# A change to a kernel

A Trainium2 kernel in raw Bass. Each change is traced through the code before it is run; then its result is given, and at the end why.

## The inputs

From the reference program:

~~~python
kernel_name = 'mk_adaln_d2_jaxref_r8_111f4b'
~~~

The reference program's inputs, by name, type and shape:

~~~text
L0_attn_x: float32 [8, 512, 128]
L0_attn_w_qkv: float32 [128, 384]
L0_attn_b_qkv: float32 [384]
L0_attn_w_proj: float32 [128, 128]
L0_attn_b_proj: float32 [128]
L0_ffn_W1: float32 [8, 256, 128]
L0_ffn_b1: float32 [8, 256]
L0_ffn_W2: float32 [8, 128, 256]
L0_ffn_b2: float32 [8, 128]
L0_ffn_Wg: float32 [8, 128]
L0_ffn_bg: float32 [8]
L0_c: float32 [8, 128]
L0_wmod: float32 [128, 768]
L1_attn_Wq: float32 [128, 768]
L1_attn_Wk: float32 [128, 768]
L1_attn_Wv: float32 [128, 1536]
L1_attn_Wg: float32 [128, 1536]
L1_attn_Wo: float32 [1536, 128]
L1_attn_conv_q: float32 [768, 4]
L1_attn_conv_k: float32 [768, 4]
L1_attn_conv_v: float32 [1536, 4]
L1_attn_Wgk: float32 [128, 12]
L1_attn_Wb: float32 [128, 12]
L1_attn_b_b: float32 [12]
L1_attn_A_log: float32 [12]
L1_attn_dt_bias: float32 [12]
L1_attn_g_norm_weight: float32 [128]
L1_ffn_router_w: float32 [128, 8]
L1_ffn_w1: float32 [128, 512]
L1_ffn_b1: float32 [512]
L1_ffn_w2: float32 [512, 128]
L1_ffn_b2: float32 [128]
L1_c: float32 [8, 128]
L1_wmod: float32 [128, 768]
~~~

## The kernel

This version passes the check below. Parts that the changes do not touch are left out, as marked.

~~~python
from contextlib import ExitStack
import concourse.bass as bass
from concourse import mybir
F32 = mybir.dt.float32
BF16 = mybir.dt.bfloat16
U32 = mybir.dt.uint32
ALU = mybir.AluOpType
ACT = mybir.ActivationFunctionType
AX = mybir.AxisListType
P = 128
MASKED = -1.0e30
ENTER, LEAVE = (0, 3), 4
EXP_LN = "natural_log_exp_and_others"
# ... lines 14 to 20 stand in the diff
    "moe_ps": 8, "moe_acc": 8, "gb_ps": 1, "gb_z": 1, "gb_e": 1, "gk_ready": 1, "z_ps": 24, "tap0": 24, "taps": 24, "taps_added": 24,
    "qkv_t": 24, "vt_ps": 12, "v_tok": 12, "gm_ready": 4, "small_ps": 1, "kt_ps": 8, "qt_ps": 8, "dec_ready": 1,
    "k_sq": 8, "q_sq": 8, "k_ss": 4, "q_ss": 4, "k_norm": 4, "q_norm": 4, "beta_ready": 4, "v_scaled": 4, "kd_ready": 4, "lower_ps": 16, "l_ps": 12,
    "dt_ready": 12, "g_ps": 12, "gd_ready": 12, "qk2_ps": 12, "pt_ready": 12,
    "bm_ready": 12, "b_out": 512, "b_in": 64, "t_ready": 4, "t_out": 128, "t_in": 1024, "x_zero": 1, "lv_ps": 64, "lv_16": 24,
    "lv_sb": 40, "ks_ps": 12, "r_ready": 12, "qs_ps": 12, "qse_ready": 12, "yd_ps": 12, "dl_ready": 12, "pd_ps": 12,
    "o_ready": 12, "su_ps": 6, "sd_ready": 3, "s_ready": 7, "gt_ps": 12, "gate_ready": 12, "osq_ready": 6,
    "ot_ready": 4, "of_ready": 4, "on_ready": 6, "og_ready": 6, "og_ps": 12, "ogt_ready": 12, "wo_ps": 4,
    "wo_done": 4, "rt_ps": 1, "rt_d": 1, "rt_e": 1, "rt_ready": 1, "f_ps": 4, "f_sb": 4, "f2_ps": 1,
}
def at(b, signal, k, ahead=0):
    return b * IN_ROW[signal.name] + ahead * IN_ROW[signal.name] + k
def wide(ap, shape):
    return ap.unsqueeze(len(ap.shape)).to_broadcast(shape)
def adaln_two_layers(nc, L0_attn_x, L0_attn_w_qkv, L0_attn_b_qkv, L0_attn_w_proj, L0_attn_b_proj, L0_ffn_W1, L0_ffn_b1,
                     L0_ffn_W2, L0_ffn_b2, L0_ffn_Wg, L0_ffn_bg, L0_c, L0_wmod, L1_attn_Wq, L1_attn_Wk, L1_attn_Wv,
                     L1_attn_Wg, L1_attn_Wo, L1_attn_conv_q, L1_attn_conv_k, L1_attn_conv_v, L1_attn_Wgk, L1_attn_Wb,
                     L1_attn_b_b, L1_attn_A_log, L1_attn_dt_bias, L1_attn_g_norm_weight, L1_ffn_router_w, L1_ffn_w1,
                     L1_ffn_b1, L1_ffn_w2, L1_ffn_b2, L1_c, L1_wmod, out):
    NB, T, D = L0_attn_x.shape
    NT = T // P
    HA, DA = 16, 8
# ... lines 43 to 48 stand in the diff
    NP = HD // 2
    NG, GH = 3, 4
    NL, LH = 2, 6
    L_16, L_SB, L_PS = 3 * NL, 5 * NL, 8 * NL
    HS = [slice(0, 8, 2), slice(1, 8, 2), slice(8, 12)]
    BEFORE = [2, 2, 3]
    BY_ROWS = [(1, 0), (0, 0), (2, 1), (0, 1), (2, 3), (0, 2), (1, 1), (0, 3), (1, 2), (2, 0), (1, 3), (2, 2)]
    FIRST, LAST = (1, 0, 2), (7, 10, 11)
    UPPER_DONE, LOWER_FROM = 4, 9
    NQK, NCV = 2 * NP, 2 * NP + HD
    FT = L1_ffn_w1.shape[1] // P
    BS = 16
    NBK = P // BS
    with ExitStack() as ctx:
        def sb(name, shape, dt=F32):
            return ctx.enter_context(nc.sbuf_tensor(name, shape, dt))
        def dram(name, shape, dt=F32):
            return nc.dram_tensor(name, shape, dt).ap()
        PS = [ctx.enter_context(nc.psum_tensor(f"bank{i}", [P, 512], F32)) for i in range(8)]
        def sig(name):
            return ctx.enter_context(nc.semaphore(name))
        ident = sb("ident", [P, P])
        ident_bf = sb("ident_bf", [P, P], BF16)
        ones = sb("ones", [P, P])
        later = sb("later", [P, P])
        upto = sb("upto", [P, P])
        mask16 = sb("mask16", [P, P])
        mask16d = sb("mask16d", [P, DK])
        mask_q = sb("mask_q", [P, P], BF16)
        mask_k = sb("mask_k", [P, GH, P], BF16)
        eye16 = sb("eye16", [NBK * HD, BS * BS])
        iota8 = sb("iota8", [P, NE])
        v_pad = sb("v_pad", [P, 32 - DA])
        eps5 = sb("eps5", [P, 1])
        eps6 = sb("eps6", [P, 1])
        wqkv = sb("wqkv", [P, 3 * D])
        wproj = sb("wproj", [P, D])
# ... lines 86 to 112 left out
        h_t = sb("h_t", [P, T])
# ... lines 114 to 118 left out
        vq = sb("vq", [P, NQK * T + NT * HD * DV])
        qk_t = vq[:, 0:NQK * T].rearrange("p (n t) -> p n t", t=T)
        v_all = vq[:, NQK * T:].rearrange("p (c h v) -> p c h v", c=NT, h=HD)
        half = HA * T // 2
        q_stack = vq[:, 0:half].bitcast(BF16).rearrange("p (h t) -> p h t", h=HA)
        k_stack = vq[:, half:2 * half].bitcast(BF16).rearrange("p (h t) -> p h t", h=HA)
        v32 = vq[:, 2 * half:2 * half + NT * HA * 32].rearrange("p (c h d) -> p c h d", c=NT, h=HA)
        o = 2 * half + NT * HA * 32
        y32 = vq[:, o:o + 4 * T].rearrange("p (g t) -> p g t", g=4)
# ... lines 128 to 142 left out
        h_0 = bm_a[:, 0:T]
# ... lines 144 to 168 left out
        fac = sb("fac", [P, 3, HD])
        acc = arena[:, 8 * HW:8 * HW + 4 * T].rearrange("p (i t) -> p i t", i=4)
        acc2 = ob_a.rearrange("p (i t) -> p i t", i=3)
        v_t = arena[:, 8 * HW + 4 * T:8 * HW + 8 * T].rearrange("p (i t) -> p i t", i=4)
        wconv = arena[:, 6 * HW:8 * HW]
        assert NCV * P <= 2 * HW
        w1t = arena[:, 8 * HW:8 * HW + NE * HT * P].rearrange("p (n m) -> p n m", m=P)
        w2t = arena[:, 8 * HW + NE * HT * P:8 * HW + 2 * NE * HT * P].rearrange("p (n m) -> p n m", m=P)
        o = 8 * HW + 2 * NE * HT * P
        hid = arena[:, o:o + 2 * HT * T].rearrange("p (i j t) -> p i j t", i=2, j=HT)
        o += 2 * HT * T
        moe = arena[:, o:o + T].rearrange("p (c d) -> p c d", c=NT)
        o += T
        p_t = arena[:, 0:4 * 10 * P].rearrange("p (i w) -> p i w", i=4)
        qkf = sb("qkf", [P, 2, T])
        rest = sb("rest", [P, T])
        qkp = sb("qkp", [P, 2, PARTS, T], BF16)
        y_tok = arena[:, 5632:5632 + T].rearrange("p (c d) -> p c d", c=NT)
        y_t = arena[:, 6144:6144 + T]
        wide_t = arena[:, 6656:6656 + T].rearrange("p (c d) -> p c d", c=NT)
        hid1 = arena[:, 0:FT * T].rearrange("p (j t) -> p j t", j=FT)
        mx = sb("mx", [P, HA, NT])
        HG = HA // 4
        mrest = sb("mrest", [P, HG * NT])
        MR = PARTS * HG * NT
        mparts = sb("mparts", [P, 2, PARTS, HG * NT], BF16)
        m_t = sb("m_t", [2 * MR, 2, P], BF16)
        rec = sb("rec", [P, HA])
        lnv = sb("lnv", [P, NT])
        comb = sb("comb", [P, NT, NE])
        comb_t = arena[0:NE, o:o + T]
        idx = sb("idx", [P, NT, 8], U32)
        qk_bounce = dram("qk_bounce", [2, PARTS, DA, HA, T], BF16)
        m_bounce = dram("m_bounce", [4, PARTS, HG * T], BF16)
        b_bounce = dram("b_bounce", [NBK, HD, BS, BS])
        t_bounce = dram("t_bounce", [2, NBK, HD, BS, BS])
        w1_bounce = dram("w1_bounce", [P, NE * HT * P])
# ... lines 206 to 211 stand in the diff
        pool_pro, dve_pro, act_pro = [ctx.enter_context(nc.semaphore(n)) for n in ("pool_pro", "dve_pro", "act_pro")]
        x_in, w_in, wc_in, gates_in = sig("x_in"), sig("w_in"), sig("wc_in"), sig("gates_in")
        v_pads = sig("v_pads")
        b2_gated, bp_gated, x_biased, lg_go = sig("b2_gated"), sig("bp_gated"), sig("x_biased"), sig("lg_go")
        xin_free, x_done, out_sent = sig("xin_free"), sig("x_done"), sig("out_sent")
        ln_var, ln_rstd, ln_xn, ln_ps, h_ready = [sig(n) for n in ("ln_var", "ln_rstd", "ln_xn", "ln_ps", "h_ready")]
        dve_step, act_step = sig("dve_step"), sig("act_step")
        qk_ps, qk_f, qk_parts, rest_made, v_ps, v_ready, stacks_in = [sig(n) for n in (
            "qk_ps", "qk_f", "qk_parts", "rest_made", "v_ps", "v_ready", "stacks_in")]
        parts_out = [sig("parts_out_q"), sig("parts_out_k")]
        s_ps, s_max, m_parts, m_ps, m_sb, m_out = [sig(n) for n in (
            "s_ps", "s_max", "m_parts", "m_ps", "m_sb", "m_out")]
        m_in = [sig("m_in_0"), sig("m_in_1"), sig("m_in_2"), sig("m_in_3")]
        st_ps, p_ready, pv_ps, y_sb, yt_ps, y_norm, y2_ps, y2_sb, proj_ps = [sig(n) for n in (
            "st_ps", "p_ready", "pv_ps", "y_sb", "yt_ps", "y_norm", "y2_ps", "y2_sb", "proj_ps")]
        lg_ps, top_d, top_e, comb_ready, ct_ps, ct_sb, b2_ps, hid_ps, hid_sb, moe_ps, moe_acc = [sig(n) for n in (
            "lg_ps", "top_d", "top_e", "comb_ready", "ct_ps", "ct_sb", "b2_ps", "hid_ps", "hid_sb", "moe_ps", "moe_acc")]
        gb_ps, gb_z, gb_e, gk_ready = [sig(n) for n in ("gb_ps", "gb_z", "gb_e", "gk_ready")]
        z_ps, tap0, taps, taps_added, qkv_t, vt_ps, v_tok = [sig(n) for n in (
            "z_ps", "tap0", "taps", "taps_added", "qkv_t", "vt_ps", "v_tok")]
        gm_ready, small_ps, kt_ps, qt_ps, dec_ready, k_sq, q_sq = [sig(n) for n in (
            "gm_ready", "small_ps", "kt_ps", "qt_ps", "dec_ready", "k_sq", "q_sq")]
        k_ss, q_ss, k_norm, q_norm, beta_ready, v_scaled, kd_ready = [sig(n) for n in (
            "k_ss", "q_ss", "k_norm", "q_norm", "beta_ready", "v_scaled", "kd_ready")]
        lower_ps = sig("lower_ps")
        l_ps, dt_ready, g_ps, gd_ready, qk2_ps, pt_ready, bm_ready = [sig(n) for n in (
            "l_ps", "dt_ready", "g_ps", "gd_ready", "qk2_ps", "pt_ready", "bm_ready")]
        b_out, b_in, t_ready, t_out, t_in = [sig(n) for n in ("b_out", "b_in", "t_ready", "t_out", "t_in")]
        x_zero, lv_ps, lv_16, lv_sb, lv_go = [sig(n) for n in ("x_zero", "lv_ps", "lv_16", "lv_sb", "lv_go")]
        ks_ps, r_ready, qs_ps, qse_ready, yd_ps, dl_ready, pd_ps, o_ready, su_ps, sd_ready, s_ready = [sig(n) for n in (
            "ks_ps", "r_ready", "qs_ps", "qse_ready", "yd_ps", "dl_ready", "pd_ps", "o_ready", "su_ps", "sd_ready", "s_ready")]
        gt_ps, gate_ready, osq_ready, ot_ready, of_ready, on_ready, og_ready, og_ps, ogt_ready, wo_ps, wo_done = [
            sig(n) for n in ("gt_ps", "gate_ready", "osq_ready", "ot_ready", "of_ready", "on_ready", "og_ready", "og_ps",
                             "ogt_ready", "wo_ps", "wo_done")]
        rt_ps, rt_d, rt_e, rt_ready, f_ps, f_sb, f2_ps = [sig(n) for n in (
            "rt_ps", "rt_d", "rt_e", "rt_ready", "f_ps", "f_sb", "f2_ps")]
        ln_bank = PS[0]
# ... lines 249 to 370 left out
        def _(pe):
            mm, tr = nc.tensor.matmul, nc.tensor.transpose
# ... lines 373 to 375 left out
            for i, (l, j) in enumerate([(l, j) for l in range(2) for j in (0, 1, 3, 4)]):
                mm(PS[0][:, i * NB:(i + 1) * NB], wmod[:, l, j, :], c_t[:, l, :], start=True, stop=True)
            for l in range(2):
                last = mm(PS[1][0:NB, l * 2 * D:(l + 1) * 2 * D].rearrange("b (j d) -> b j d", j=2), c_t[:, l, :],
# ... lines 380 to 387 left out
                if i % 4 == 3:
                    last.then_inc(prologue_ps, 1)
            pe.wait_ge(prologue_sb, 1 + 2 * NW // 4)
            def transpose_norm(b, k):
                pe.wait_ge(ln_xn, at(b, ln_xn, k + 1))
                for t in range(NT):
                    last = tr(ln_bank[:, t * P:(t + 1) * P], xn[:, t, :], ident[:, :])
                last.then_inc(ln_ps, 1)
            def enter_norm(b, ahead):
                transpose_norm(b, ENTER[ahead])
            def enter_qkv(b, ahead):
                pe.wait_ge(h_ready, at(b, h_ready, ENTER[ahead] + 1))
                if ahead:
                    pe.wait_ge(gate_ready, at(b, gate_ready, NG * (NT - 1)))
                for i in range(2):
                    mm(qk_banks[i][:, :], wqkv[:, i * D:(i + 1) * D], h_0, start=True, stop=True).then_inc(qk_ps, 1)
                for t in range(NT):
                    last = mm(v_bank[:, t * D:(t + 1) * D], h_0[:, t * P:(t + 1) * P], wqkv[:, 2 * D:3 * D], start=True, stop=True)
                last.then_inc(v_ps, 1)
            enter_norm(0, 0)
            enter_qkv(0, 0)
            with pe.Fori(0, NB) as b:
                lowers = [0]
                def layer_norm(k):
                    transpose_norm(b, k)
                    pe.wait_ge(h_ready, at(b, h_ready, k + 1))
                def lower():
                    lowers[0] += 1
                    return at(b, lower_ps, lowers[0])
                pe.wait_ge(stacks_in, at(b, stacks_in, IN_ROW["stacks_in"]))
                pe.wait_ge(v_ready, at(b, v_ready, 1))
                pe.wait_ge(v_pads, at(b, v_pads, 1))
                def scores(h):
                    for t in range(NT):
                        n = h * NT + t
                        ps, e = score_bank(n), (t + 1) * P
                        if n >= 32:
# ... lines 425 to 431 stand in the diff
                    if g == 0:
                        pe.wait_ge(x_done, at(b, x_done, 1))
                    else:
                        pe.wait_ge(m_sb, at(b, m_sb, g))
                    tr(max_bank[0:2 * MR, 0:P // 2].bitcast(BF16), mparts[:, :, :, :].rearrange("p i n m -> p (i n m)"), ident_bf[:, :]).then_inc(m_ps, 1)
                def scores_t(h):
                    if h % HG == 0:
                        pe.wait_ge(m_in[h // HG], at(b, m_in[h // HG], 16))
                    lots = [[0], [1], [2, 3]]
                    for i, lot in enumerate(lots):
                        ps, c0 = score_t_bank(h, i), 0
                        if h >= 11:
                            pe.wait_ge(p_ready, at(b, p_ready, 3 * (h - 2) + i + 1))
                        elif h == 10:
                            pe.wait_ge(s_max, at(b, s_max, HA * NT))
                        elif 1 <= h < 10:
# ... lines 448 to 454 stand in the diff
                        last.then_inc(st_ps, 1)
                def weigh(pair):
                    if pair % 2 == 0 and pair:
                        pe.wait_ge(y_sb, at(b, y_sb, pair // 2))
                    pe.wait_ge(p_ready, at(b, p_ready, 6 * pair + 6))
                    c0 = 0
                    for j in range(NT):
                        n = T - j * P
                        for h in (2 * pair, 2 * pair + 1):
                            r = 32 * (h % 4)
                            last = mm(y_bank[r:r + 32, j * P:T], v32[:, j, h, :], p_t[:, h % 4, c0:c0 + n],
                                      start=(j == 0), stop=(j == NT - 1))
                        c0 += n
                    last.then_inc(pv_ps, 1)
                LAG = 8
                for h in range(LAG):
                    scores(h)
                    if h == 5:
                        move_maxima(0)
                for h in range(HA):
                    if h + LAG < HA:
                        scores(h + LAG)
                    scores_t(h)
                    if h in (1, 5, 9):
                        move_maxima(h // 4 + 1)
                    if h % 2 and h > 1:
                        weigh(h // 2 - 1)
                weigh(HA // 2 - 1)
                pe.wait_ge(y_sb, at(b, y_sb, 4))
                for t in range(NT):
                    ps = yt_banks[t]
                    for g in range(4):
                        last = tr(ps[:, g * P:(g + 1) * P], y32[:, g, t * P:(t + 1) * P], ident[:, :])
                    last.then_inc(yt_ps, 1)
                ps = y2_bank
                for t in range(NT):
                    pe.wait_ge(y_norm, at(b, y_norm, t + 1))
# ... lines 492 to 495 left out
                for t in range(NT):
                    last = mm(ps[:, t * D:(t + 1) * D], y_t[:, t * P:(t + 1) * P], wproj[:, :], start=True, stop=True)
# ... lines 498 to 500 left out
                for t in range(NT):
                    last = mm(ps[:, t * NE:(t + 1) * NE], h_t[:, t * P:(t + 1) * P], router0[:, :], start=True, stop=True)
                last.then_inc(lg_ps, 1)
                pe.wait_ge(w_in, at(b, w_in, 32))
                def expert_in(e):
                    for j in range(HT):
# ... lines 507 to 510 left out
                        mm(ps[:, :], w1t[:, n, :], h_t[:, :], start=True, stop=True).then_inc(hid_ps, 1)
                def expert_out(e):
# ... lines 513 to 516 left out
                    for t in range(NT):
                        for j in range(HT):
                            last = mm(ps[:, t * D:(t + 1) * D], hid[:, e % 2, j, t * P:(t + 1) * P], w2t[:, e * HT + j, :],
# ... lines 520 to 531 left out
                for t in range(NT):
                    last = mm(ps[:, t * D:(t + 1) * D], comb_t[0:NE, t * P:(t + 1) * P], b2e[:, :], start=True, stop=True)
# ... lines 534 to 540 left out
                for t in range(NT):
                    last = mm(ps[:, t * 2 * HD:(t + 1) * 2 * HD], h_t[:, t * P:(t + 1) * P], wgb[:, :], start=True, stop=True)
# ... lines 543 to 554 left out
                def decays():
                    pe.wait_ge(gk_ready, at(b, gk_ready, 1))
                    steps_of = gk[:, :, :].rearrange("p c h -> p (c h)")
                    for k, mask in enumerate((upto, later, ones)):
                        last = mm(dec_bank[:, k * NT * HD:(k + 1) * NT * HD], mask[:, :], steps_of, start=True, stop=True)
                    last.then_inc(small_ps, 1)
                pe.wait_ge(wc_in, at(b, wc_in, 48))
                def convolve(i):
                    tiles = lots(pe_stops)[i]
                    for n in range(tiles.start + (Z_LEAD if i else 0), min(tiles.stop + Z_LEAD, NCV)):
# ... lines 565 to 573 left out
                        mm(ps[:, :], wconv[:, n * P:(n + 1) * P], h_t[:, :], start=True, stop=True).then_inc(z_ps, 1)
# ... lines 575 to 598 left out
                def mask(c):
                    pe.wait_ge(gm_ready, at(b, gm_ready, c + 1))
                    for g in range(NG):
# ... lines 602 to 608 left out
                        mm(ps[:, :], later[:, :], gm[:, GH * g:GH * (g + 1), :].rearrange("p h w -> p (h w)"), start=True, stop=False)
                        mm(ps[:, :], ident_bf[:, :], mask_k[:, :, :].rearrange("p h w -> p (h w)"), start=False, stop=True).then_inc(l_ps, 1)
# ... lines 611 to 613 left out
                def key_products(c, banks, with_first, done, ready):
                    sl = slice(c * P, (c + 1) * P)
                    for n, (g, j) in enumerate(BY_ROWS):
# ... lines 617 to 621 left out
                        last = mm(banks[g][:, j * P:(j + 1) * P], qk_t[rows, NP + h // 2, sl], qk_t[rows, with_first + h // 2, sl],
# ... lines 623 to 640 left out
                def levels(c):
# ... lines 642 to 652 left out
                    for s in range(8):
                        for g in range(NL):
# ... lines 655 to 667 left out
                            for j in range(LH):
                                h = LH * g + j
                                o = j * DK
                                if s == 6:
                                    last = mm(ps[DK:P, o:o + DK], bms[c % 2][0:DK, h, DK:P], tw[0:DK, h, :], start=True, stop=True)
                                    continue
                                if s == 7:
                                    last = mm(ps[0:DK, o:o + DK], u64[DK:P, h, :], xw[DK:P, h, DK:P], start=True, stop=True)
                                    continue
                                for q in (0, DK) if s != 4 else (0,):
# ... lines 678 to 691 left out
                                    last = mm(out_at, lhs, rhs, start=True, stop=True)
                            last.then_inc(lv_ps, 1)
                def gate_proj(c):
                    for g in range(NG):
# ... lines 696 to 700 left out
                        mm(ps[:, :], h_t[:, c * P:(c + 1) * P], wgate[:, g * 512:(g + 1) * 512], start=True, stop=True).then_inc(gt_ps, 1)
                def scan(c):
# ... lines 703 to 711 left out
                    for name, done, banks in (("ks", ks_ps, ks_banks), ("qs", qs_ps, low_banks)):
# ... lines 713 to 715 left out
                        elif name == "qs" and c + 1 == NT:
                            pe.wait_ge(qk_f, at(b, qk_f, 2, 1))
                            pe.wait_ge(v_ready, at(b, v_ready, 1, 1))
                        for n, (g, j) in enumerate(BY_ROWS):
# ... lines 720 to 723 left out
                            last = mm(banks[g][:, j * P:(j + 1) * P], lhs, state[rows, h // 2, :], start=True, stop=True)
# ... lines 725 to 728 left out
                    for g in range(NG):
# ... lines 730 to 735 left out
                        for j, h in enumerate(range(HD)[HS[g]]):
                            last = mm(ps[:, j * P:(j + 1) * P], xw[:, h, :], rb[:, h, :], start=True, stop=True)
                        last.then_inc(yd_ps, 1)
                    if c + 1 < NT:
                        pe.wait_ge(kd_ready, at(b, kd_ready, c + 1))
                        for i, lot in enumerate((range(0, 4), range(4, NP))):
                            pe.wait_ge(dl_ready, at(b, dl_ready, NG * c + (2 if i == 0 else 3)))
                            ps = su_banks[i]
                            for n in lot:
                                for s in range(2):
                                    last = mm(ps[DK * s:DK * (s + 1), n % 4 * DV:(n % 4 + 1) * DV], kd[:, c % 2, 2 * n + s, :],
                                              dl[:, 2 * n + s, :], start=True, stop=True)
                            last.then_inc(su_ps, 1)
                    for g in range(NG):
# ... lines 750 to 753 left out
                        for j, h in enumerate(range(HD)[HS[g]]):
                            last = mm(ps[:, j * P:(j + 1) * P], pt[:, c % 2, h, :], dl[:, h, :], start=True, stop=True)
                        last.then_inc(pd_ps, 1)
                def project(c):
# ... lines 758 to 770 left out
                    for h in range(HD):
                        last = mm(ps[:, 0:D], ogt[:, h, :], wo[:, h, :], start=(h == 0), stop=(h == HD - 1))
# ... lines 773 to 782 left out
                for t in range(NT):
                    last = mm(ps[:, t * NE:(t + 1) * NE], h_t[:, t * P:(t + 1) * P], router1[:, :], start=True, stop=True)
                last.then_inc(rt_ps, 1)
                for j in range(FT):
                    mm(f_bank(j)[:, :], w1[:, j * P:(j + 1) * P], h_t[:, :], start=True, stop=True).then_inc(f_ps, 1)
                pe.wait_ge(f_sb, at(b, f_sb, FT))
                ps = f2_bank
                for t in range(NT):
                    for j in range(FT):
                        last = mm(ps[:, t * D:(t + 1) * D], hid1[:, j, t * P:(t + 1) * P], w2[:, j, :], start=(j == 0), stop=(j == FT - 1))
                last.then_inc(f2_ps, 1)
                pe.wait_ge(rt_d, at(b, rt_d, 1))
        @block.vector
        def _(dve):
            V = nc.vector
            pro = [0]
            def then(ins):
                pro[0] += 1
                ins.then_inc(dve_pro, 1)
                dve.wait_ge(dve_pro, pro[0])
            dve.wait_ge(prologue_ps, 1)
            mod4 = mod_t[:, :, :].rearrange("p (n k) b -> p n k b", k=2)
            ps4 = PS[0][:, 0:8 * NB].rearrange("p (n k b) -> p n k b", k=2, b=NB)
            V.tensor_copy(mod4[:, :, 0, 0:NB], ps4[:, :, 0, :])
            then(V.tensor_scalar(mod4[:, :, 1, 0:NB], ps4[:, :, 1, :], 1.0, None, ALU.add))
            V.tensor_copy(mod_t[:, :, NB:NB + 1], mod_t[:, :, 0:1])
            then(V.tensor_copy(g_tmp, PS[1][0:NB, :]))
            then(V.scalar_tensor_tensor(g_rows, g_tmp, -1.0, g_tmp, ALU.mult, ALU.max))
            then(V.tensor_scalar(g_rows, g_rows, 0.25, None, ALU.max))
            then(V.tensor_scalar(g_tmp, g_tmp, 0.0, 2.0, ALU.is_ge, ALU.mult))
            V.scalar_tensor_tensor(g_rows, g_tmp, -1.0, g_rows, ALU.add, ALU.mult).then_inc(prologue_sb, 1)
            for n in range(2 * NW // 4):
                dve.wait_ge(prologue_ps, n + 2)
                dst = w1t if n < NW // 4 else w2t
                V.tensor_copy(dst[:, n % (NW // 4) * 4:n % (NW // 4) * 4 + 4, :],
                              PS[2 + n % 6][:, :].rearrange("p (n m) -> p n m", m=P)).then_inc(prologue_sb, 1)
            dve.wait_ge(consts_in, CONSTS)
            dve.wait_ge(act_pro, 1)
            V.tensor_scalar(neg_a[:, :], neg_a[:, :], -1.0, None, ALU.mult)
            then(V.tensor_scalar(wo[:, :, :], wo[:, :, :], gnorm[:, 0:1], None, ALU.mult))
# ... lines 823 to 828 stand in the diff
            def step():
                steps[0] += 1
                return at(row[0], dve_step, steps[0])
            def statistics(b, k, src):
                for t in range(NT):
                    last = V.bn_stats(st[:, t, :], src[:, t, :])
                last.then_inc(dve_step, 1)
                dve.wait_ge(dve_step, step())
                V.tensor_tensor(mv[:, 0, :], st[:, :, 1], st[:, :, 4], ALU.add)
                V.tensor_tensor(mv[:, 2, :], st[:, :, 2], st[:, :, 5], ALU.add)
                V.tensor_tensor(mv[:, 1, :], st[:, :, 1], st[:, :, 4], ALU.subtract).then_inc(dve_step, 1)
                dve.wait_ge(dve_step, step())
                V.tensor_scalar(mv[:, 0, :], mv[:, 0, :], 0.5, None, ALU.mult)
                V.scalar_tensor_tensor(mv[:, 1, :], mv[:, 1, :], D / 4.0, mv[:, 1, :], ALU.mult, ALU.mult).then_inc(dve_step, 1)
                dve.wait_ge(dve_step, step())
                V.tensor_tensor(mv[:, 1, :], mv[:, 1, :], mv[:, 2, :], ALU.add).then_inc(ln_var, 1)
            def normalise(b, k, src):
                dve.wait_ge(ln_rstd, at(b, ln_rstd, k + 1))
                for t in range(NT):
                    last = V.tensor_scalar(xn[:, t, :], src[:, t, :], mv[:, 0, t:t + 1], rstd[:, t:t + 1], ALU.subtract, ALU.mult)
                last.then_inc(ln_xn, 1)
            def modulate(b, k, dst, mod):
                dve.wait_ge(ln_ps, at(b, ln_ps, k + 1))
                V.tensor_scalar(dst, ln_bank[:, :], mod[:, 1:2], mod[:, 0:1], ALU.mult, ALU.add).then_inc(h_ready, 1)
            def enter_stats(b, ahead):
                dve.wait_ge(x_in, at(b, x_in, 16, ahead))
                V.tensor_copy(mod_0[:, :], mod_t[:, 0:2, bass.ds(b + ahead, 1)].rearrange("p n a -> p (n a)")).then_inc(dve_step, 1)
                dve.wait_ge(dve_step, step())
                statistics(b, ENTER[ahead], xin)
            def enter_norm(b, ahead):
                normalise(b, ENTER[ahead], xin)
            def enter_h(b, ahead):
                modulate(b, ENTER[ahead], h_0, mod_0[:, :])
            def enter_qkv(b, ahead):
                dve.wait_ge(v_ps, at(b, v_ps, 1, ahead))
                V.tensor_tensor(v32[:, :, :, 0:DA], v_bank[:, :].rearrange("p (c h d) -> p c h d", c=NT, h=HA),
                                bv[:, :].rearrange("p (h d) -> p h d", h=HA).unsqueeze(1).to_broadcast([P, NT, HA, DA]), ALU.add).then_inc(v_ready, 1)
            for stage in (enter_stats, enter_norm, enter_h, enter_qkv):
                stage(0, 0)
            with dve.Fori(0, NB) as b:
# ... lines 869 to 879 left out
                for g in range(4):
                    for h in range(HG * g, HG * g + HG):
                        for t in range(NT):
                            n = h * NT + t
                            dve.wait_ge(s_ps, at(b, s_ps, n + 1))
                            last = V.reduce_max(mx[:, h, t:t + 1], score_bank(n)[:, 0:(t + 1) * P], AX.X)
                            last.then_inc(s_max, 1)
                    m = mx[:, HG * g:HG * (g + 1), :].rearrange("p h c -> p (h c)")
                    dve.wait_ge(s_max, at(b, s_max, HG * NT * (g + 1)))
# ... lines 889 to 897 left out
                for t in range(NT):
# ... lines 899 to 902 left out
                    V.tensor_tensor(y_tok[:, t, :].rearrange("p (h d) -> p h d", d=DA), ps[:, :, 0:DA],
                                       wide(rec[:, :], [P, HA, DA]), ALU.mult).then_inc(y_norm, 1)
# ... lines 905 to 984 left out
                def convolve(i):
                    for n in lots(tap_stops)[i]:
                        dve.wait_ge(tap0, at(b, tap0, n + 1))
                        ps, a = z_bank(n), acc[:, n % 4, :]
                        for k in (2, 3):
                            ins = V.scalar_tensor_tensor(a[:, k:T], ps[:, 0:T - k], conv[:, n, 3 - k:4 - k], a[:, k:T], ALU.mult, ALU.add)
# ... lines 991 to 1164 left out
        def _(act):
# ... lines 1166 to 1181 left out
            def enter_qkv(b, ahead):
                for i in range(2):
                    act.wait_ge(qk_ps, at(b, qk_ps, i + 1, ahead))
                    A.activation(qkf[:, i, :], qk_banks[i][:, :], ACT.Identity, bias=bqk[:, i:i + 1]).then_inc(qk_f, 1)
# ... lines 1186 to 1188 left out
            with act.Fori(0, NB) as b:
# ... lines 1190 to 1202 left out
                for h in range(HA):
                    if h >= 4 and h % 2 == 0:
                        act.wait_ge(pv_ps, at(b, pv_ps, h // 2 - 1))
                    c0 = 0
                    for i, n in enumerate((T, T - P, T - 2 * P + P)):
                        act.wait_ge(st_ps, at(b, st_ps, 3 * h + i + 1))
                        A.activation(p_t[:, h % 4, c0:c0 + n], score_t_bank(h, i)[:, 0:n], ACT.Exp, scale=SA).then_inc(p_ready, 1)
                        c0 += n
# ... lines 1211 to 1235 left out
                def first_tap(n):
# ... lines 1237 to 1240 left out
                    A.activation(acc2[:, n % 3, 0:T - 1], z_bank(n)[:, 0:T - 1], ACT.Identity, scale=conv[:, n, 2:3]).then_inc(tap0, 1)
# ... lines 1242 to 1373 left out
        def _(pool):
# ... lines 1375 to 1409 left out
            def parts(b, ahead, i):
                pool.wait_ge(qk_f, at(b, qk_f, i + 1, ahead))
                if ahead:
                    pool.wait_ge(parts_out[i], at(b, parts_out[i], 16 * PARTS))
                f, one = qkf[:, i, :], ones[:, 0:1].to_broadcast([P, T])
                G.tensor_tensor(qkp[:, i, 0, :], f, one, ALU.mult).then_inc(qk_parts, 1)
                pool.wait_ge(qk_parts, at(b, qk_parts, PARTS * i + 1, ahead))
                G.tensor_tensor(rest[:, :], f, qkp[:, i, 0, :], ALU.subtract).then_inc(rest_made, 1)
                pool.wait_ge(rest_made, at(b, rest_made, 2 * i + 1, ahead))
                G.tensor_tensor(qkp[:, i, 1, :], rest[:, :], one, ALU.mult).then_inc(qk_parts, 1)
                pool.wait_ge(qk_parts, at(b, qk_parts, PARTS * i + 2, ahead))
                G.tensor_tensor(rest[:, :], rest[:, :], qkp[:, i, 1, :], ALU.subtract).then_inc(rest_made, 1)
                pool.wait_ge(rest_made, at(b, rest_made, 2 * i + 2, ahead))
                G.tensor_tensor(qkp[:, i, 2, :], rest[:, :], one, ALU.mult).then_inc(qk_parts, 1)
                pool.wait_ge(qk_parts, at(b, qk_parts, PARTS * i + 3, ahead))
# ... lines 1425 to 1428 left out
            def enter_qkv(b, ahead):
# ... lines 1430 to 1433 left out
                pad = v_pad[:, :].unsqueeze(1).unsqueeze(1).to_broadcast([P, NT, HA, 32 - DA])
# ... lines 1435 to 1438 left out
            with pool.Fori(0, NB) as b:
# ... lines 1440 to 1445 left out
                def convolve(i):
                    for n in lots(add_stops)[i]:
                        pool.wait_ge(taps, at(b, taps, n + 1))
                        G.tensor_tensor(acc[:, n % 4, 1:T], acc[:, n % 4, 1:T], acc2[:, n % 3, 0:T - 1], ALU.add).then_inc(taps_added, 1)
# ... lines 1450 to 1473 left out
                        pool.wait_ge(gm_ready, at(b, gm_ready, 3))
                        zero = v_pad[DK:P, 1:2].unsqueeze(1).to_broadcast([P - DK, HD, DK])
                        G.tensor_tensor(xw[DK:P, :, 0:DK], zero, zero, ALU.mult).then_inc(x_zero, 1)
                def scale_v(c):
                    pool.wait_ge(v_tok, at(b, v_tok, HD))
                    if c == 0:
                        pool.wait_ge(x_zero, at(b, x_zero, 1))
                    pool.wait_ge(k_norm, at(b, k_norm, c + 1))
                    G.tensor_tensor(v_all[:, c, :, :], v_all[:, c, :, :], wide(rn[:, c, HD:2 * HD], [P, HD, DV]), ALU.mult).then_inc(v_scaled, 1)
                def rms(c):
                    pool.wait_ge(yd_ps, at(b, yd_ps, NG * (c + 1)))
                    pool.wait_ge(o_ready, at(b, o_ready, NG * (c + 1)))
                    G.tensor_tensor(osq, ob, ob, ALU.mult).then_inc(osq_ready, 1)
                def scale(c):
                    if c + 1 < NT:
                        pool.wait_ge(on_ready, at(b, on_ready, c + 1))
                        pool.wait_ge(gate_ready, at(b, gate_ready, NG * (c + 1)))
                        G.tensor_tensor(og, ob, gate[:, :, :], ALU.mult).then_inc(og_ready, 1)
                    else:
                        for g in range(NG):
                            hs = slice(GH * g, GH * (g + 1))
                            pool.wait_ge(gate_ready, at(b, gate_ready, NG * c + g + 1))
                            if g == 0:
                                pool.wait_ge(o_ready, at(b, o_ready, NG * NT))
                            G.tensor_tensor(og[:, hs, :], ob[:, hs, :], gate[:, hs, :], ALU.mult).then_inc(og_ready, 1)
                walk = {"conv": convolve, "mask": mask, "gram": gram, "levels": levels, "scale_v": scale_v, "scan": scan, "rms": rms, "scale": scale,
                        "enter_qkv": lambda ahead: enter_qkv(b, ahead), "enter_q": lambda ahead: enter_q(b, ahead),
                        "enter_k": lambda ahead: enter_k(b, ahead)}
                for name, c in pool_stages:
                    if name in walk and (name, c) != ("rms", NT - 1):
                        walk[name](c)
        @block.sync
        def _(sp):
            for dst, src in const_loads:
                sp.dma_start(dst, src).then_inc(consts_in, 16)
            sp.wait_ge(prologue_sb, 1)
# ... lines 1510 to 1518 stand in the diff
            def tokens(b, ahead):
                sp.wait_ge(xin_free, at(b, xin_free, 1, ahead))
                sp.dma_start(xin[:, :, :], L0_attn_x[bass.ds((b + ahead) % NB, 1), :, :].rearrange("a (c p) d -> p (a c) d", p=P)).then_inc(x_in, 16)
            def enter_parts(b, ahead):
                for i in range(2):
                    for n in range(PARTS):
                        sp.wait_ge(qk_parts, at(b, qk_parts, PARTS * i + n + 1, ahead))
                        sp.dma_start(qk_bounce[i, n].rearrange("d h t -> h d t"), qkp[:, i, n, :]).then_inc(parts_out[i], 16)
# ... lines 1527 to 1533 stand in the diff
                    sp.dma_start(q_stack[PARTS * DA * part:PARTS * DA * (part + 1), :, :].rearrange("p h t -> p (h t)"), of_part).then_inc(stacks_in, 16)
                sp.wait_ge(parts_out[1], at(b, parts_out[1], 16 * PARTS, ahead))
                all_parts = qk_bounce[1].rearrange("n d h t -> (n d) (h t)").unsqueeze(0).to_broadcast([PARTS, PARTS * DA, HA * T])
                sp.dma_start(k_stack[0:KS, :, :].rearrange("p h t -> p (h t)"), all_parts).then_inc(stacks_in, 16)
            tokens(0, 0)
            enter_parts(0, 0)
            with sp.Fori(0, NB) as b:
                sp.wait_ge(x_done, at(b, x_done, 1))
                sp.dma_start(gates[:, :, :].rearrange("p i d -> p (i d)"),
                                gate_rows[bass.ds(b, 1), :].rearrange("a n -> (a n)").partition_broadcast(P)).then_inc(gates_in, 16)
                sp.dma_start(w1t.rearrange("p n m -> p (n m)"), w1_bounce).then_inc(w_in, 16)
                sp.dma_start(w2t.rearrange("p n m -> p (n m)"), w2_bounce).then_inc(w_in, 16)
                nq, nv = HD * DK, HD * DV
                sp.dma_start(wconv[:, 0:nq], L1_attn_Wq).then_inc(wc_in, 16)
                sp.dma_start(wconv[:, nq:2 * nq], L1_attn_Wk).then_inc(wc_in, 16)
                sp.dma_start(wconv[:, 2 * nq:2 * nq + nv], L1_attn_Wv).then_inc(wc_in, 16)
                for g in range(4):
# ... lines 1551 to 1557 stand in the diff
                    for q in range(NBK):
                        r = slice(BS * q, BS * (q + 1))
                        sp.dma_start(b_bounce[q].rearrange("h j i -> j h i"), bms[c % 2][r, :, r]).then_inc(b_out, 16)
                    sp.wait_ge(b_out, at(b, b_out, 16 * NBK * (c + 1)))
                    sp.dma_start(blk[:, :], b_bounce.rearrange("q h j i -> (q h) (j i)")).then_inc(b_in, 16)
                    sp.wait_ge(t_ready, at(b, t_ready, c + 1))
                    sp.dma_start(t_bounce[0].rearrange("q h i k -> (q h) (i k)"), blk_t[:, :]).then_inc(t_out, 16)
                    sp.dma_start(t_bounce[1].rearrange("q h i k -> (q h) (i k)"), blk_x[:, :]).then_inc(t_out, 16)
                    sp.wait_ge(t_out, at(b, t_out, 32 * (c + 1)))
                    for q in range(NBK):
                        r, d = slice(BS * q, BS * (q + 1)), slice(BS * q % DK, BS * q % DK + BS)
                        sp.dma_start(t16[r, :, d], t_bounce[0, q].rearrange("h i k -> i h k")).then_inc(t_in, 16)
                        sp.dma_start(x16[r, :, d], t_bounce[1, q].rearrange("h i k -> i h k")).then_inc(t_in, 16)
                enter_parts(b, 1)
            sp.wait_ge(stacks_in, at(NB, stacks_in, IN_ROW["stacks_in"]))
_INS = ['L0_attn_x', 'L0_attn_w_qkv', 'L0_attn_b_qkv', 'L0_attn_w_proj', 'L0_attn_b_proj', 'L0_ffn_W1', 'L0_ffn_b1', 'L0_ffn_W2',
        'L0_ffn_b2', 'L0_ffn_Wg', 'L0_ffn_bg', 'L0_c', 'L0_wmod', 'L1_attn_Wq', 'L1_attn_Wk', 'L1_attn_Wv', 'L1_attn_Wg',
        'L1_attn_Wo', 'L1_attn_conv_q', 'L1_attn_conv_k', 'L1_attn_conv_v', 'L1_attn_Wgk', 'L1_attn_Wb', 'L1_attn_b_b',
        'L1_attn_A_log', 'L1_attn_dt_bias', 'L1_attn_g_norm_weight', 'L1_ffn_router_w', 'L1_ffn_w1', 'L1_ffn_b1', 'L1_ffn_w2',
        'L1_ffn_b2', 'L1_c', 'L1_wmod']
_OUT = ((8, 512, 128), 'float32')
def kernel(**inputs):
    import numpy as _np
    import concourse.bacc as _bacc
    from concourse import mybir as _mybir
    from concourse.bass_utils import run_bass_kernel_spmd as _run
    nc = _bacc.Bacc("TRN2", target_bir_lowering=False, num_devices=1, dynamic_dma_scratch_size=2048)
    arrays, args = {}, []
    for name in _INS:
        a = _np.ascontiguousarray(inputs[name])
        arrays[f"in_{name}_dram"] = a
        args.append(nc.dram_tensor(f"in_{name}_dram", a.shape, _mybir.dt.from_np(a.dtype), kind="ExternalInput").ap())
    shape, dtype = _OUT
    args.append(nc.dram_tensor("out_dram", shape, _mybir.dt.from_np(_np.dtype(dtype)), kind="ExternalOutput").ap())
    adaln_two_layers(nc, *args)
    r = _run(nc, [arrays], core_ids=[0])
    return r.results[0]["out_dram"]
~~~

## The check

Each version is built for the chip and then run in the instruction-level simulator with its race detector on. The run must end, and the outputs must be finite and agree with the reference within bounds. A version can fail by a data race, a semaphore race, a deadlock, NaN or inf, wrong values, a read of memory that it has not written, or a refusal by the build. The simulator fills memory that was never written with NaN and refuses most reads of bytes that still belong to an earlier tile.

## Change 1, to the kernel above

~~~diff
--- before.py
+++ after.py
@@ -14,7 +14,7 @@
 IN_ROW = {
     "x_in": 16, "b2_gated": 1, "bp_gated": 1, "x_biased": 1, "w_in": 32, "wc_in": 48, "gates_in": 16, "v_pads": 1, "xin_free": 1, "x_done": 1, "out_sent": 16,
     "ln_var": 4, "ln_rstd": 4, "ln_xn": 4, "ln_ps": 4, "h_ready": 4, "dve_step": 221, "act_step": 21, "pool_step": 0,
-    "qk_ps": 2, "qk_f": 2, "qk_parts": 6, "rest_made": 4, "v_ps": 1, "v_ready": 1, "parts_out_q": 48, "parts_out_k": 48, "stacks_in": 80, "s_ps": 64,
+    "qk_ps": 2, "qk_f": 2, "qk_parts": 6, "rest_made": 4, "v_ps": 1, "v_ready": 1, "parts_out_q": 48, "parts_out_k": 48, "stacks_in": 144, "s_ps": 64,
     "s_max": 64, "m_parts": 4, "m_ps": 4, "m_sb": 4, "m_out": 64, "m_in_0": 16, "m_in_1": 16, "m_in_2": 16, "m_in_3": 16, "st_ps": 48,
     "p_ready": 48, "pv_ps": 8, "y_sb": 4, "yt_ps": 4, "y_norm": 4, "y2_ps": 1, "y2_sb": 1, "proj_ps": 1, "lg_ps": 1,
     "top_d": 1, "top_e": 1, "comb_ready": 1, "ct_ps": 1, "ct_sb": 1, "b2_ps": 1, "hid_ps": 16, "hid_sb": 16,
@@ -43,6 +43,7 @@
     SA = DA ** -0.5
     PARTS = 3
     KS = PARTS * PARTS * DA
+    MS = P - PARTS
     NE, HID = L0_ffn_W1.shape[:2]
     HT = HID // P
     HD, DK, DV = 12, 64, 128
@@ -206,6 +207,7 @@
         w2_bounce = dram("w2_bounce", [P, NE * HT * P])
         gate_rows = dram("gate_rows", [NB, 4 * D])
         one_rows = dram("one_rows", [PARTS, HA * T], BF16)
+        zero_rows = dram("zero_rows", [48, HA * T], BF16)
         consts_in, masks_made, zeros_made, silu_c, prologue_ps, prologue_sb, rows_out, weights_out = [
             ctx.enter_context(nc.semaphore(n)) for n in
             ("consts_in", "masks_made", "zeros_made", "silu_c", "prologue_ps", "prologue_sb", "rows_out", "weights_out")]
@@ -425,7 +427,7 @@
                             pe.wait_ge(s_max, at(b, s_max, n - 2))
                         elif n >= 6:
                             pe.wait_ge(s_max, at(b, s_max, n - 5))
-                        mm(ps[:, 0:e], q_stack[0:KS, h, t * P:e], k_stack[0:KS, h, 0:e], start=True, stop=False)
+                        mm(ps[:, 0:e], q_stack[0:MS, h, t * P:e], k_stack[0:MS, h, 0:e], start=True, stop=False)
                         mm(ps[:, t * P:e], ident_bf[:, :], mask_q[:, :], start=False, stop=True).then_inc(s_ps, 1)
                 def move_maxima(g):
                     pe.wait_ge(m_parts, at(b, m_parts, g + 1))
@@ -448,7 +450,7 @@
                             pe.wait_ge(p_ready, at(b, p_ready, 3 * (h - 1) + i + 1))
                         for j in lot:
                             n = T - j * P
-                            mm(ps[:, c0:c0 + n], k_stack[0:KS + PARTS, h, j * P:(j + 1) * P], q_stack[0:KS + PARTS, h, j * P:T],
+                            mm(ps[:, c0:c0 + n], k_stack[:, h, j * P:(j + 1) * P], q_stack[:, h, j * P:T],
                                start=True, stop=False)
                             last = mm(ps[:, c0:c0 + P], ident_bf[:, :], mask_k[:, 0, :], start=False, stop=True)
                             c0 += n
@@ -823,6 +825,8 @@
             V.memset(t16[:, :, :], 0.0)
             V.memset(x16[:, :, :], 0.0)
             V.memset(u32[:, :, :], 0.0).then_inc(xin_free, 1)
+            dve.wait_ge(rows_out, 16)
+            V.memset(q_stack[0:48, :, :], 0.0)
             V.memset(k_stack[0:PARTS, :, :], 1.0).then_inc(prologue_sb, 1)
             V.memset(mparts[:, :, :, :], 0.0).then_inc(x_done, 1)
             row, steps = [0], [0]
@@ -1510,9 +1514,10 @@
             sp.dma_start(gate_rows, g_rows).then_inc(rows_out, 16)
             sp.wait_ge(prologue_sb, 2 + 2 * NW // 4)
             sp.dma_start(one_rows, k_stack[0:PARTS, :, :].rearrange("p h t -> p (h t)")).then_inc(out_sent, 16)
+            sp.dma_start(zero_rows, q_stack[0:48, :, :].rearrange("p h t -> p (h t)")).then_inc(rows_out, 16)
             sp.dma_start(w1_bounce, w1t.rearrange("p n m -> p (n m)")).then_inc(weights_out, 16)
             sp.dma_start(w2_bounce, w2t.rearrange("p n m -> p (n m)")).then_inc(weights_out, 16)
-            sp.wait_ge(rows_out, 16)
+            sp.wait_ge(rows_out, 32)
             sp.wait_ge(out_sent, 16)
             sp.wait_ge(weights_out, 32)
             sp.wait_ge(silu_c, 1)
@@ -1527,7 +1532,10 @@
                 if ahead:
                     sp.wait_ge(qs_ps, at(b, qs_ps, NG * NT))
                     sp.wait_ge(r_ready, at(b, r_ready, NG * NT))
-                sp.dma_start(k_stack[KS:KS + PARTS, :, :].rearrange("p h t -> p (h t)"), one_rows).then_inc(stacks_in, 16)
+                sp.dma_start(k_stack[MS:P, :, :].rearrange("p h t -> p (h t)"), one_rows).then_inc(stacks_in, 16)
+                for stack in (q_stack, k_stack):
+                    for a, z in ((KS, KS + 5), (KS + 5, MS)):
+                        sp.dma_start(stack[a:z, :, :].rearrange("p h t -> p (h t)"), zero_rows[0:z - a, :]).then_inc(stacks_in, 16)
                 sp.wait_ge(parts_out[0], at(b, parts_out[0], 16 * PARTS, ahead))
                 for part in range(PARTS):
                     of_part = qk_bounce[0, part].rearrange("d h t -> d (h t)").unsqueeze(0).to_broadcast([PARTS, DA, HA * T])
@@ -1551,7 +1559,7 @@
                     sp.wait_ge(m_sb, at(b, m_sb, g + 1))
                     sp.dma_start(m_bounce[g].rearrange("p (a t) -> (p a) t", t=P), m_t[MR * (g % 2):MR * (g % 2 + 1), g % 2, :]).then_inc(m_out, 16)
                     sp.wait_ge(m_out, at(b, m_out, 16 * (g + 1)))
-                    sp.dma_start(q_stack[KS:KS + PARTS, HG * g:HG * (g + 1), :], m_bounce[g].rearrange("p (h t) -> p h t", t=T)).then_inc(m_in[g], 16)
+                    sp.dma_start(q_stack[MS:P, HG * g:HG * (g + 1), :], m_bounce[g].rearrange("p (h t) -> p h t", t=T)).then_inc(m_in[g], 16)
                 tokens(b, 1)
                 for c in range(NT):
                     sp.wait_ge(bm_ready, at(b, bm_ready, NG * (c + 1)))
~~~

### Trace

1. Diff, hunk by hunk.
- `IN_ROW`: `stacks_in` goes from 80 to 144 per row.
- `MS = P - PARTS` = 125. `KS` stays 3*3*8 = 72.
- New DRAM tensor `zero_rows`, [48, 8192] BF16.
- `scores`: contraction over partitions 0:125 of `q_stack` and `k_stack`, formerly 0:72.
- `scores_t`: contraction over all 128 partitions, formerly 0:75.
- DVE prologue: a wait on `rows_out` 16, then a memset of `q_stack[0:48]` to 0 before the `k_stack[0:PARTS]` memset.
- SP prologue: a DMA `zero_rows <- q_stack[0:48]` raising `rows_out` by 16; the later wait becomes 32.
- `enter_parts`: ones go to `k_stack[125:128]`; four DMAs write zeros to rows 72:77 and 77:125 of both stacks.
- The maxima DMA writes `q_stack[125:128]`, formerly rows 72:75.

2. Count of `stacks_in`. The DMAs in `enter_parts` are one for ones, four for zeros, three in `for part in range(PARTS)`, and one for all key parts. That is 9*16 = 144. PE waits for `at(b, stacks_in, 144)`: 144 at b=0, 720 at b=4, 1152 at b=7. The prologue call gives 144, and each loop trip adds 144 for the next one. After trip 7 the total is 9*144 = 1296, and the final SP wait is `at(NB, ..., 144)` = 8*144+144 = 1296. Nine DMAs share one semaphore, but every wait asks for the full sum. Could an increment of the next row help meet the wait of row b? The `stacks_in` DMAs of the next `enter_parts` come after SP has waited for `qs_ps` of this trip, which PE raises long after its own `stacks_in` wait. The count is exact.

3. Shapes. For (72, 77), z-a = 5, source `zero_rows[0:5, :]` is [5, 8192]; the destination view is [5, 16*512] = [5, 8192]. For (77, 125), z-a = 48 matches all of `zero_rows`. Both sides are BF16, so no cast on an SP queue. The partition is dim 0 and later dims stay in the row. The ones take 3 rows into 125:128, matching `one_rows` [3, 8192]. The maxima DMA has 3 rows, 4 heads, 512 columns on each side. All legal.

4. Row coverage. `q_stack`: rows 0:72 from parts (24 rows for each of 3), 72:77 and 77:125 zeros, 125:128 maxima. `k_stack`: 0:72 parts, 72:125 zeros, 125:128 ones. No row is written by two of the nine `stacks_in` DMAs, so their completion order does not matter. `scores` reads 0:125, all covered by `stacks_in`. `scores_t` also reads 125:128 of `q_stack`, covered by `m_in[h // HG]` at 16, and of `k_stack`, covered by `stacks_in`. Nothing unwritten is read. The product over 72:125 is 0*0, so the sums stay; the maxima still meet the ones.

5. Does the maxima DMA race with `scores`? With LAG 8, at h=0 PE reads head 8 in `scores(8)` while the DMA for g=0 may write heads 0:4 in partitions 125:128. `scores` stops at partition 125 (exclusive), so no byte is shared whatever the head. This was also the role of `KS` before: the boundary moved with both lines.

6. Prologue on DVE. `dve.wait_ge(rows_out, 16)` needs `sp.dma_start(gate_rows, g_rows).then_inc(rows_out, 16)`. SP issues that after `wait_ge(prologue_sb, 1)`, raised by DVE's `g_rows` instruction far earlier. SP's next wait, `2 + 2 * NW // 4`, comes after the issue. No cycle. At that moment the second `rows_out` DMA cannot have been issued, since it follows the `k_stack` memset's increment, so value 16 is met by one DMA only. The definition of `g_rows` is left out; if it lies in `vq`, this wait holds the memset behind its read.

7. What else may live in `q_stack[0:48]` in the prologue? The definitions of `wmod` and the raw weights are left out. PE's readers of them end with the last `prologue_ps` increment, and DVE has waited for all of `n + 2` up to 1 + 2*NW//4 before the memset; `consts_in` has also been waited for in full. A reader on ACT or Pool would be unseen; this remains a small doubt.

8. Publication of the zeros. The `q_stack` memset carries no increment, while the next DVE memset raises `prologue_sb`. Is that enough? The Trainium skill's PSUM page calls the VectorE queue strict FIFO, and the completion-attached increment belongs to a later instruction on the same queue; the memsets of `t16`, `x16` and `u32` follow the same form with one increment. SP waits for that value before reading `q_stack`. The memset covers partitions 0:48 from 0 and BF16 in SBUF, which DVE accepts.

9. `rows_out` 32 before `enter_parts(0, 0)`: 16 from `gate_rows`, 16 from `zero_rows`, both needed. This orders the DRAM write of `zero_rows` before its reads, and the SBUF read of `q_stack[0:48]` before the parts DMA overwrites rows 0:72. `out_sent` 16 does so for `one_rows` and `k_stack[0:3]`. As the skill's DMA page warns, queue order would not do; here a full-count wait stands between.

10. The next-trip writes. `q_stack` is `vq` floats 0:4096 and `k_stack` 4096:8192. `qk_t` takes 0:6144, and `v_all` from 6144, so the new rows 72:125 cover q and k pairs and v of chunks 0 and part of 1. The zero DMAs are issued after `qs_ps` = 12 and `r_ready` = 12. Do the upper partitions have other readers? `rows` in the products picks a half by head; `qs` issues all 12 heads over `BY_ROWS`, and `LAST = (7, 10, 11)` ends the third group at the last one. Matmuls complete in program order, so `qs_ps` 12 covers odd heads too. `key_products` for chunk 3 feeds `pt`, and its stage position is left out; rows 0:72 hold both halves' partitions and were already overwritten under these waits.

11. But `q_stack` was formerly written only after the extra `parts_out[0]` wait. Does that wait guard `vq`? It counts DMAs from `qkp` to `qk_bounce`, whose issue waits `qk_parts`, already passed by SP before the zero DMAs. It adds no reader of `vq`. `v_all` readers are whole-partition instructions guarded by `r_ready`; chunks 0 and 1 are earlier still.

12. Reverse side: `qk_t` of trip b overwrites the zero rows. Its writers already had to follow the `scores_t` reads in the same columns, since those matmuls read partitions 0:75 there. The widened reads are the same instructions on the same queue; a writer confined to partitions 75:128 is not shown in the printed code. Every trip then writes the zeros anew.

13. Weighing. No SBUF growth, counts agree, each new row has a writer before its reader. The riskiest access is the early zero write into `q_stack[72:125]` for the next trip, closed by `sp.wait_ge(qs_ps, at(b, qs_ps, NG * NT))` and the `r_ready` wait. What is left is unseen aliases in the prologue. The forecast is a pass.

Verdict before the run: it passes the check (chance of passing: 90 in 100).

### Result

The version passed the check. It also gave the right result on a Trainium2 chip.

## Why change 1 passed

A near version failed with a data race:

~~~text
RaceCondition: Single-core race (core 0)
WRITE(vq) without proper synchronization with prior op READ(vq) that updates rows_out to 16, but this WRITE only waited on rows_out >= 0. The prior op is SDMA packets on HWDGE queue of SP (qSPDynamicHW) engines 0,1,2,3,4,5,6,7 (#31 on engine 0).
Prior Instruction I-6281 :  SP DMACopy wait:S[prologue_sb]>=1 out=[dt.float32@gate_rows_set:[[512, 8], [1, 512]]] in=[dt.float32@vq_set:[[12288, 8], [1, 512]]] queue=qSPDynamicHW mode=Copy oob_is_err=True cce_op=AluOpType.bypass single_packet=False ant_dge_precooked=True  update:S[rows_out]+=16
Current Instruction I-2756 : DVE Memset out=[dt.uint32@vq_set:[[12288, 48], [1, 4096]]] mode=Const constant=0 
~~~

From that version to this one (the hunks that bear on the fault; 4 others are left out):

~~~diff
--- before.py
+++ after.py
@@ -825,4 +826,5 @@
             V.memset(x16[:, :, :], 0.0)
             V.memset(u32[:, :, :], 0.0).then_inc(xin_free, 1)
+            dve.wait_ge(rows_out, 16)
             V.memset(q_stack[0:48, :, :], 0.0)
             V.memset(k_stack[0:PARTS, :, :], 1.0).then_inc(prologue_sb, 1)
~~~

The easiest place to break was the new prologue memset `V.memset(q_stack[0:48, :, :], 0.0)`. `q_stack` is a view of `vq`, and the message shows that the DMA to `gate_rows` reads 8 partitions by 512 floats of `vq`. So `g_rows`, whose definition is left out, lies there.

SP issues that DMA after `prologue_sb` reaches 1. In the near version DVE went to the memset with no wait on the DMA. The message names this pair: a READ(vq) that raises `rows_out` to 16 (I-6281) and a Memset of 48 partitions by 4096 uint32 (I-2756) that "only waited on rows_out >= 0".

This version puts `dve.wait_ge(rows_out, 16)` before the memset. The second `rows_out` DMA is issued only after the `prologue_sb` increment that follows the memset, so only the gate DMA can meet the 16. The Trainium skill's DMA page says that the full increment means the transfer is complete.

The steady state holds as well. Nine DMAs make 144 in `stacks_in`. Rows 72:125 hold zeros in both stacks, `scores` stops at `MS` = 125, below the maxima rows 125:128, and the next trip's zero writes follow `qs_ps` and `r_ready` at 12.

The trace in hindsight. The forecast was right. Step 6 decided it: it found the wait, showed that one DMA alone can meet it, and left open whether `g_rows` lies in `vq`. The near version's message settles that it does. Step 10 is false in "rows 0:72 hold both halves' partitions": the upper half is 64:128, of which those rows hold only 64:72; the new rows 72:125 take in 53 more partitions of it. Steps 7, 10, 11 and 12 rested partly on left-out lines: other prologue users of `vq`, the place of `key_products`, the readers of `v_all`, and the writers of `qk_t`. The clean race-detector run settles those doubts for the simulator; the chip run shows a right result only.

To carry over. When a prologue memset is added on a view of a shared buffer, look for DMAs still reading another view of the same bytes, and check that the memset's engine waits for their full semaphore count, which no later DMA can meet.
